# A change to a kernel

A Trainium2 kernel in raw Bass. Each change is traced through the code before it is run; then its result is given, and at the end why.

## The inputs

From the reference program:

~~~python
kernel_name = 'mk_recurrent_d1_jaxref_r4_51abd4'
~~~

The reference program's inputs, by name, type and shape:

~~~text
L0_attn_x: float32 [1, 2048, 512]
L0_attn_Wq: float32 [512, 2048]
L0_attn_bq: float32 [2048]
L0_attn_Wk: float32 [512, 512]
L0_attn_bk: float32 [512]
L0_attn_Wv: float32 [512, 512]
L0_attn_bv: float32 [512]
L0_attn_Wo: float32 [2048, 512]
L0_attn_bo: float32 [512]
L0_ffn_gate_w: float32 [32, 512]
L0_ffn_bias: float32 [32]
L0_ffn_w_gate: float32 [32, 256, 512]
L0_ffn_w_up: float32 [32, 256, 512]
L0_ffn_w_down: float32 [32, 512, 256]
L0_ffn_sg: float32 [256, 512]
L0_ffn_su: float32 [256, 512]
L0_ffn_sd: float32 [512, 256]
~~~

## The kernel

This version passes the check below. Parts that the changes do not touch are left out, as marked.

~~~python
from contextlib import ExitStack
import numpy as np
import concourse.bass as bass
from concourse import mybir
F32 = mybir.dt.float32
F32R = mybir.dt.float32r
BF16 = mybir.dt.bfloat16
U32 = mybir.dt.uint32
ACT = mybir.ActivationFunctionType
ALU = mybir.AluOpType
AX = mybir.AxisListType
P = 128
T, C = 2048, 512
HEADS, KV, HD = 16, 4, 128
G = HEADS // KV
E, K, CAP = 32, 6, 192
I = 256
NT, NC = T // P, C // P
TG, NG = 512, T // 512
# ... lines 20 to 26 left out
ROPED = HEADS + KV
UNITS = [4 * (r + 1) for r in range(NG)]
BEFORE = [sum(UNITS[:r]) for r in range(NG)]
HU = sum(UNITS)
PRING, NRING = 4, 8
C_ID, C_MASK, C_UPPER, C_ONES, C_ITEM, C_BASE = 0, 128, 256, 384, 512, 544
# ... lines 33 to 52 left out
def project(nc, ins, d, keep, block):
    with ExitStack() as ctx:
        sb = lambda n, s, dt=F32: ctx.enter_context(nc.sbuf_tensor(n, s, dt, align_bytes=64))
        sem = keep["semaphore"]
# ... lines 57 to 63 left out
        t1, row_out = sb("t1", [P, NG, TG]), sb("row_out", [P, 4, C])
# ... lines 65 to 82 left out
        wk, dk = sb("wk", [P, K, NT]), sb("dk", [P, K, NT])
        wsum, wrec = sb("wsum", [P, NT]), sb("wrec", [P, NT])
        scat = sb("scat", [P, K, NT], U32)
# ... lines 86 to 93 left out
        held = sb("held", [P, K, NT])
# ... lines 95 to 108 left out
        row_stored = [sem(f"row_stored{k}") for k in range(4)]
# ... lines 110 to 112 left out
        zero_ready, table_cleared, scattered = sem("zero_ready"), sem("table_cleared"), sem("scattered")
# ... lines 114 to 120 left out
        down_psum, down_evicted = sem("down_psum"), sem("down_evicted")
# ... lines 122 to 130 left out
        xv = ins["x"].rearrange("(n p) c -> p n c", p=P)
        xnv = d["xn"].rearrange("(n p) c -> p n c", p=P)
        @block.sync
        def _(sp):
            sp.dma_start(xn[:, 0:2, :], xv[:, 0:2, :]).then_inc(x_half_loaded, 16)
            sp.dma_start(xn[:, 2:4, :], xv[:, 2:4, :]).then_inc(x_loaded[0], 16)
            sp.dma_start(cst[:, :], ins["cst"]).then_inc(const_loaded, 16)
            sp.dma_start(wv[:, :, :], ins["wv"]).then_inc(wv_loaded, 16)
            for q in range(1, NG):
                sp.dma_start(xn[:, 4 * q:4 * q + 4, :], xv[:, 4 * q:4 * q + 4, :]).then_inc(x_loaded[q], 16)
            sp.dma_start(rope[:, :, :], ins["rope"]).then_inc(rope_loaded, 16)
            for b in range(2):
                sp.dma_start(w_raw[:, b, :], ins["wqk"][b]).then_inc(w_loaded[b], 16)
# ... lines 144 to 147 left out
            sp.dma_start(d["slot_token"].rearrange("(p n) o -> p (n o)", p=P), zero_u[:, :]).then_inc(table_cleared, 16)
            for t in range(NT):
                sp.wait_ge(v_evicted, t + 1)
                sp.dma_start(d["v"][t * P:(t + 1) * P, :], row_out[:, t % 4, :]).then_inc(row_stored[t % 4], 16)
            sp.wait_ge(xn_stored, 16 * NG)
            sp.wait_ge(xt_psum, NT)
            sp.dma_start(sgu, ins["sgu"]).then_inc(shared_loaded, 16)
            sp.dma_start(sdn, ins["sdn"]).then_inc(shared_loaded, 16)
            for u in range(NG):
                sp.sem_inc(rot_stored[u], 16)
            def store(n):
                for u in range(NG):
                    sp.wait_ge(rot_ready, 4 * n + u + 1)
                    sp.dma_start(d["qk"][bass.ds(n, 1), :, u * TG:(u + 1) * TG], t1[:, u:u + 1, :])\
                      .then_inc(rot_stored[u], 16)
            with sp.Fori(0, PAIRS - 1) as i:
                for b in range(2):
                    store(2 * i + b)
                    sp.dma_start(w_raw[:, b:b + 1, :], ins["wqk"][bass.ds(2 * i + b + 2, 1)].rearrange("a p c -> p a c"))\
                      .then_inc(w_loaded[b], 16)
            store(ROPED - 2)
            store(ROPED - 1)
# ... lines 170 to 172 left out
        def _(pool):
# ... lines 174 to 176 left out
            first, second, unit = (cst[0:2, C_ID + k:C_ID + k + 1].to_broadcast([2, C]) for k in (0, 1, C_ONES - C_ID))
# ... lines 178 to 182 left out
            def bias_rows(raw, top_row, parts):
                bias_link(parts[:, :], raw[:, :], unit, ALU.mult)
                bias_link(raw[:, :], raw[:, :], parts[:, :].bitcast(F32), ALU.subtract)
                bias_link(raw[:, :], raw[:, :], second, ALU.mult)
                bias_link(top_row[:, :], parts[:, :].bitcast(F32), first, ALU.mult)
# ... lines 188 to 192 left out
            for t in range(NT):
                for k in range(K):
                    pool.indirect_dma_start(
                        d["slot_token"], bass.IndirectOffsetOnAxis(ap=scat[:, k, t:t + 1], axis=0),
                        tok[:, t:t + 1], None, bounds_check=E * CAP - 1, oob_is_err=False).then_inc(scattered, 16)
# ... lines 198 to 201 left out
            for c in range(NC):
                one = slice(c, c + 1)
                pool.wait_ge(rot_ready, 8 * c + 48)
                nc.gpsimd.tensor_tensor(blocks(sgu_hi[:, one, :]), blocks(sgu[:, one, :]), ones.to_broadcast([P, 1, C // P, P]), ALU.mult)\
# ... lines 206 to 211 left out
            nc.gpsimd.tensor_tensor(blocks(sdn_hi), blocks(sdn), ones.to_broadcast([P, NI, C // P, P]), ALU.mult)\
# ... lines 213 to 216 left out
        def _(act):
            act.dma_start(gw[:, :, :], ins["gate_w"]).then_inc(gw_loaded, 16)
            act.dma_start(bv[:, :], ins["bv"].rearrange("a c -> (a c)").partition_broadcast(2)).then_inc(small_loaded, 16)
            act.dma_start(keep["bias_row"][:, :], ins["bo"].rearrange("a c -> (a c)").partition_broadcast(P)).then_inc(bias_loaded, 16)
            act.dma_start(ebias[:, :], ins["ebias"].partition_broadcast(P)).then_inc(small_loaded, 16)
            act.dma_start(tok[:, :], ins["tok"]).then_inc(tok_loaded, 16)
# ... lines 223 to 225 left out
            def transposed(t):
                act.wait_ge(xt_psum, t + 1)
                nc.scalar.activation(xt_hi[:, :, t * P:(t + 1) * P],
                                     p_t[:, t % 2, :].rearrange("p (c n) -> p c n", c=NC), ACT.Copy).then_inc(xt_hi_ready, 1)
                if t % 4 == 3 and t + 1 < NT:
                    deviation(t // 4 + 1)
            def logits(g):
                act.wait_ge(logits_psum, g + 1)
                nc.scalar.activation(t1[0:E, g, :], p_p[0:E, g, :], ACT.Copy).then_inc(logits_copied, 1)
            def value_rows(t):
                act.wait_ge(v_psum, t + 1)
                if t >= 4:
                    act.wait_ge(row_stored[t % 4], 16 * (t // 4))
                nc.scalar.activation(row_out[:, t % 4, :], p_v[:, t % 2, :], ACT.Copy).then_inc(v_evicted, 1)
            def weight_hi(b, count):
                act.wait_ge(w_loaded[b], 16 * count)
                nc.scalar.activation(w_hi[:, b, :], w_raw[:, b, 0:C], ACT.Copy).then_inc(w_hi_ready, 1)
            deviation(0)
            act.wait_ge(wv_loaded, 16)
            nc.scalar.activation(wv_hi[:, :, :], wv[:, :, :], ACT.Copy).then_inc(wv_hi_ready, 1)
            do = {"transpose": transposed, "logits": logits, "values": value_rows}
            for what, at in FRONT:
                do[what](at)
# ... lines 249 to 269 left out
            with act.Fori(0, PAIRS - 1) as i:
# ... lines 271 to 283 left out
            for g in range(NG):
                if g + 1 < NG:
                    silu(g + 1)
                for r in range(4):
                    t = 4 * g + r
                    act.wait_ge(down_psum, t + 1)
                    act.wait_ge(row_stored[t % 4], 16 * (4 + t // 4))
                    nc.scalar.activation(row_out[:, t % 4, :], p_v[:, t % 2, :], ACT.Copy).then_inc(down_evicted, 1)
                    act.wait_ge(down_evicted, t + 1)
                    act.dma_start(d["shared"][t * P:(t + 1) * P, :], row_out[:, t % 4, :]).then_inc(row_stored[t % 4], 16)
        @block.vector
        def _(dve):
# ... lines 296 to 318 left out
            for q in range(NG):
# ... lines 320 to 326 left out
                link(v.tensor_tensor(tmp[:, s], rstd[:, s], rstd[:, s], ALU.mult))
                link(v.tensor_tensor(tmp[:, s], tmp[:, s], var[:, s], ALU.mult))
                link(v.tensor_scalar(tmp[:, s], tmp[:, s], -0.5, 1.5, ALU.mult, ALU.add))
                link(v.tensor_tensor(rstd[:, s], rstd[:, s], tmp[:, s], ALU.mult))
                for t in range(4 * q, 4 * q + 4):
                    v.tensor_scalar(xn[:, t, :], xn[:, t, :], mv[:, t, 0:1], rstd[:, t:t + 1],
                                    ALU.subtract, ALU.mult).then_inc(xn_ready, 1)
# ... lines 334 to 357 left out
            dve.sem_inc(t2_done, 4)
# ... lines 359 to 362 left out
            v.scalar_tensor_tensor(ra, logit, -1.0, logit, ALU.mult, ALU.min).then_inc(na_ready, 1)
# ... lines 364 to 367 left out
            link(v.scalar_tensor_tensor(ra, ra, -1.0, hot(0), ALU.mult, ALU.mult))
# ... lines 369 to 373 left out
            link(v.tensor_tensor(rc, rc, rb, ALU.mult))
            link(v.tensor_tensor(ra, ra, rc, ALU.add))
            link(v.tensor_scalar(ra, ra, 0.5, None, ALU.mult))
# ... lines 377 to 387 left out
            for k in range(K):
# ... lines 389 to 391 left out
            for k in range(2, K - 1):
                link(v.tensor_tensor(rc, rc, hot(k), ALU.add))
            link(v.tensor_tensor(sel_b[:, :, :], rc, hot(K - 1), ALU.add))
# ... lines 395 to 399 left out
            for k in range(K):
                link(v.tensor_tensor(rc, hot(k), score, ALU.mult))
                link(v.tensor_reduce(wk[:, k, :], rc, AX.X, ALU.add))
            dve.wait_ge(pos_ready, 1)
            link(v.tensor_scalar(rb, p_pos, float(CAP), FAR, ALU.is_ge, ALU.mult))
            link(v.tensor_tensor(rb, p_pos, rb, ALU.add))
            link(v.tensor_tensor(rb, rb, cst[:, C_BASE:C_BASE + E].unsqueeze(1).to_broadcast([P, NT, E]), ALU.add))
            for k in range(K):
                link(v.tensor_tensor(rc, hot(k), rb, ALU.mult))
                link(v.tensor_reduce(dk[:, k, :], rc, AX.X, ALU.add))
            v.tensor_copy(scat[:, :, :], dk[:, :, :]).then_inc(route_ready, 1)
            def rotate(n, u, scale):
                dve.wait_ge(t2_done, 4 * n + u + 5)
                v.scalar_tensor_tensor(t1[:, u, :], t1[:, u, :], scale, t2[:, u, :],
                                       ALU.mult, ALU.add).then_inc(rot_ready, 1)
            def head(n, b, scale, more):
                for u in range(NG):
# ... lines 417 to 419 left out
                    v.scalar_tensor_tensor(t1[:, u, :], p_p[:, u, :], w_raw[:, b, C:C + 1], rope[:, 0, cols],
                                           ALU.add, ALU.mult)
                    v.scalar_tensor_tensor(t2[:, u, :], swapped[:, u % 2, :], scale, rope[:, 1, cols],
                                           ALU.mult, ALU.mult).then_inc(t2_done, 1)
                    if u:
                        rotate(n, u - 1, scale)
                    if u == 1 and more:
                        weight_lo(1 - b, n + 2)
                rotate(n, NG - 1, scale)
            dve.wait_ge(rope_loaded, 16)
            with dve.Fori(0, HEADS // 2) as i:
                head(2 * i, 0, QSCALE, True)
                head(2 * i + 1, 1, QSCALE, True)
            with dve.Fori(HEADS // 2, PAIRS - 1) as i:
# ... lines 434 to 437 left out
            for g in range(NG):
                for i in range(NI):
                    dve.wait_ge(silu_ready, NI * g + i + 1)
                    link(v.tensor_tensor(t1[:, i, :], t1[:, i, :], p_p[:, 2 + i, :], ALU.mult))
# ... lines 442 to 449 left out
            for k in range(2, K):
# ... lines 451 to 453 left out
            link(v.tensor_tensor(wk[:, :, :], wk[:, :, :], held[:, :, :], ALU.mult))
            for k in range(K):
                v.scalar_tensor_tensor(keep["weight"][:, k, :], wk[:, k, :], ROUTE_SCALE, wrec[:, :], ALU.mult, ALU.mult)
            link(v.tensor_copy(keep["slot"][:, :, :], dk[:, :, :]))
        @block.tensor
        def _(pe):
# ... lines 460 to 490 left out
            do = {"transpose": transposes, "logits": logits, "values": values}
            for what, at in FRONT:
                do[what](at)
# ... lines 494 to 516 left out
            with pe.Fori(0, PAIRS) as i:
# ... lines 518 to 548 left out
    return {"turned": rot_ready, "row_stored": row_stored, "scattered": scattered, "xn_stored": xn_stored, "wv_ready": wv_ready,
            "shared_ready": shared_ready, "down_psum": down_psum, "down_evicted": down_evicted, "bias_loaded": bias_loaded}
def attention_parts(nc, keep):
    with ExitStack() as ctx:
        sb = lambda n, s, dt=F32: ctx.enter_context(nc.sbuf_tensor(n, s, dt, align_bytes=64))
        m = {"prob": sb("prob", [P, HU * TG])}
        m |= {n: sb(n, [P, PRING, TG], F32R) for n in ("pt_hi", "pt_lo")}
        m |= {n: sb(n, [P, 2, TG]) for n in ("inv_cols", "head_out")}
        m |= {"mask": sb("mask", [P, TG]), "chunk_min": sb("chunk_min", [P, NRING, 4]), "row_min": sb("row_min", [P, NRING]),
              "chunk_sum": sb("chunk_sum", [P, NG, 4, NG])}
        m |= {n: sb(n, [P, NG, 4]) for n in ("row_sum", "inv_sum")}
    return m
def attend(nc, ins, d, keep, block, early, parts, mlp):
    JU = G * HU
    SRING, TRING = 5, 2
    LAG = 2
# ... lines 565 to 569 left out
    sem = keep["semaphore"]
# ... lines 571 to 576 left out
    v_hi, v_lo = (band(k).rearrange("p (n c) -> p n c", c=HD) for k in range(2))
    prob, pt_hi, pt_lo, inv_cols, head_out, mask, chunk_min, row_min, chunk_sum, row_sum, inv_sum = (
        parts[n] for n in ("prob", "pt_hi", "pt_lo", "inv_cols", "head_out", "mask", "chunk_min", "row_min", "chunk_sum", "row_sum",
                           "inv_sum"))
    cst = keep["cst"]
    ident, ones = cst[:, C_ID:C_ID + P], cst[:, C_ONES:C_ONES + P]
    p_s, p_t, p_o = keep["psum"][:, 0:5, :], keep["psum"][:, 5:7, :], keep["psum"][:, 7, :]
    mask_ready, diagonal_seen = sem("mask_ready"), sem("diagonal_seen")
    q_loaded = [sem(f"q_loaded{r}") for r in range(NG)]
    k_loaded = [sem(f"k_loaded{r}") for r in range(NG)]
    v_loaded = [sem(f"v_loaded{r}") for r in range(NG)]
    split_hi = sem("split_hi")
    q_split, k_split, v_split = sem("q_split"), sem("k_split"), sem("v_split")
    scores_ready, min_chain, min_ready, exp_done = sem("scores_ready"), sem("min_chain"), sem("min_ready"), sem("exp_done")
# ... lines 591 to 597 stand in the diff
    groups = [(g, r) for g in range(G) for r in range(NG)]
    def rows(g, r):
        return [(i, 16 * g + 4 * r + i, r + 1) for i in range(4)]
    def chunk_index(g, r, i, c):
        return HU * g + BEFORE[r] + i * (r + 1) + c
    def first_key(r, i, c):
        return TG * c - (TG // 2 if i == 0 and c == r > 0 else 0)
    def width(r, i, c):
        return (first_key(r, i, c + 1) if c < r else TG * r + P * (i + 1)) - first_key(r, i, c)
    def prob_at(r, i, key):
        return TG * (BEFORE[r] + i * (r + 1)) + key
    def unit_index(g, r, k):
        return HU * g + BEFORE[r] + k
    def first_row(r, k):
        return max(0, k - 4 * r)
    chunks = [(g, r, i, c) for g in range(G + 1) for r in range(NG) for i in range(4) for c in range(r + 1)]
    opening = [("chunk", *c) for c in chunks[:AHEAD - HOLD]]
# ... lines 615 to 623 stand in the diff
            want = min(want, JU) if u + 1 + AHEAD - HOLD < JU else u + 1 + AHEAD - HOLD
# ... lines 625 to 631 stand in the diff
        for j in range(KV):
            do(j, j < KV - 1)
    @block.sync
    def _(sp):
        def load(j, g, r):
            if g == 0:
                sp.wait_ge(k_split, 4 * j + r + 1)
                sp.dma_start(k_raw[:, r:r + 1, :], d["qk"][bass.ds(HEADS + j, 1), :, r * TG:(r + 1) * TG]
                             .rearrange("a p n -> p a n")).then_inc(k_loaded[r], 16)
            sp.wait_ge(q_split, 16 * j + 4 * g + r + 1)
            sp.dma_start(q_raw[:, r:r + 1, :], d["qk"][bass.ds(G * j + g, 1), :, r * TG:(r + 1) * TG]
                         .rearrange("a p n -> p a n")).then_inc(q_loaded[r], 16)
            if g == 0:
                sp.wait_ge(v_split, 4 * j + r + 1)
                sp.dma_start(v_raw[:, 4 * r:4 * r + 4, :],
                             d["v"].rearrange("(n p) c -> p n c", p=P)[:, 4 * r:4 * r + 4, bass.ds(j * HD, HD)])\
                  .then_inc(v_loaded[r], 16)
# ... lines 649 to 668 stand in the diff
            blocks = lambda m: m.rearrange("p (a b) -> p a b", b=P) if len(m.shape) == 2 else m
            nc.gpsimd.tensor_tensor(blocks(hi), blocks(raw), ones.unsqueeze(1).to_broadcast([P, TG // P, P]),
                                    ALU.mult).then_inc(split_hi, 1)
            pool.wait_ge(split_hi, count)
            nc.gpsimd.tensor_tensor(lo, raw, hi.bitcast(F32), ALU.subtract).then_inc(done, 1)
        for s in (q_split, k_split, v_split):
            pool.sem_inc(s, 4)
        pool.sem_inc(scores_ready, SCORE_CREDIT)
        pool.sem_inc(pv_done, PV_CREDIT)
# ... lines 678 to 683 stand in the diff
        for name in ("x_psum", "gu_ready", "gu_done", "y_done", "in_ready", "dn_ready"):
            pool.sem_inc(mlp[name], 2)
        for b in range(2):
            pool.sem_inc(mlp["stored"][b], 16)
        pool.sem_inc(mlp["y_evicted"], 1)
        pool.wait_ge(early["turned"], 4 * ROPED)
        pool.wait_ge(early["shared_ready"], NC + 1)
        with pool.Fori(0, KV) as j:
            at = [0]
            def nth():
                at[0] += 1
                return 24 * j + at[0]
            def queries(g, r):
                cols = slice(r * TG, (r + 1) * TG)
                pool.wait_ge(q_loaded[r], 64 * j + 16 * g + 16)
                pool.wait_ge(scores_ready, JU * j + HU * g - HU + BEFORE[r] + UNITS[r] + SCORE_CREDIT)
                split(q_hi[:, cols], q_lo[:, cols], q_raw[:, r, :], q_split, nth())
            def keys(r):
                cols = slice(r * TG, (r + 1) * TG)
                pool.wait_ge(k_loaded[r], 16 * j + 16)
                pool.wait_ge(scores_ready, JU * j + SCORE_CREDIT)
                split(k_hi[:, cols], k_lo[:, cols], k_raw[:, r, :], k_split, nth())
            def values(r):
                pool.wait_ge(v_loaded[r], 16 * j + 16)
                pool.wait_ge(pv_done, JU * j - UNITS[NG - 1] + 4 * r + 4 + PV_CREDIT)
# ... lines 709 to 717 left out
            for g, r in groups[NG:]:
# ... lines 719 to 721 left out
        pool.wait_ge(v_split, 4 * KV + 4)
        pool.wait_ge(index_loaded, 16)
        pool.wait_ge(early["xn_stored"], 16 * NG)
        for e in range(2):
            for h in range(2):
                pool.indirect_dma_start(token_rows[:, e, h, :], None, d["xn"],
                                        bass.IndirectOffsetOnAxis(ap=keep["index"][:, 2 * e + h:2 * e + h + 1], axis=0),
                                        bounds_check=T - 1, oob_is_err=False).then_inc(mlp["gathered"][e], 16)
        pool.wait_ge(scores_ready, JU * KV + SCORE_CREDIT)
        for e in range(2):
            whole = lambda m: m.rearrange("p c (u v) -> p (c u) v", v=P)
            pool.wait_ge(mlp["gu_loaded"][e], 16)
            nc.gpsimd.tensor_tensor(whole(mlp["gu_hi"][e]), whole(mlp["gu_raw"][:, e, :, :]),
                                    ones.unsqueeze(1).to_broadcast([P, NC * 2 * I // P, P]), ALU.mult).then_inc(split_hi, 1)
            pool.wait_ge(split_hi, 24 * KV + e + 1)
            nc.gpsimd.tensor_tensor(mlp["gu_lo"][e], mlp["gu_raw"][:, e, :, :], mlp["gu_hi"][e].bitcast(F32),
                                    ALU.subtract).then_inc(mlp["first_gu"], 1)
    @block.scalar
    def _(act):
        def head(j, more, begin=False):
            late = [] if begin else late_chunks()
            def exp(g, r, i, c):
                row, m, w = 16 * g + 4 * r + i, chunk_index(g, r, i, c), width(r, i, c)
                if c == 0:
                    act.wait_ge(min_ready, 64 * j + row + 1)
                at = prob_at(r, i, first_key(r, i, c))
                nc.scalar.activation(prob[:, at:at + w], p_s[:, m % SRING, 0:w], ACT.Exp,
                                     bias=row_min[:, row % NRING:row % NRING + 1], scale=-1.0,
                                     accum_out=chunk_sum[:, r, i, c:c + 1]).then_inc(exp_done, 1)
            def chunk(g, r, i, c):
                late.append((g, r, i, c))
# ... lines 753 to 791 stand in the diff
        for_each_head(act, head)
    @block.vector
    def _(dve):
        v = nc.vector
        dve.wait_ge(early["down_psum"], NT)
        v.memset(mask[:, 0:TG - P], 0.0).then_inc(mask_ready, 1)
        v.tensor_copy(mask[:, TG - P:TG], cst[:, C_MASK:C_MASK + P]).then_inc(mask_ready, 1)
        dve.wait_ge(mask_ready, 2)
        def head(j, more, begin=False):
            def chunk(g, r, i, c):
                m, row = chunk_index(g, r, i, c), 16 * g + 4 * r + i
                dve.wait_ge(scores_ready, JU * j + m + 1 + SCORE_CREDIT)
                s = p_s[:, m % SRING, 0:width(r, i, c)]
                least = row_min[:, row % NRING:row % NRING + 1]
# ... lines 806 to 811 left out
                if r == 0:
                    dve.sem_inc(diagonal_seen, 1)
                    masked(least, 3e38).then_inc(min_ready, 1)
                    return
                made = (HU - 2 * UNITS[0]) * (4 * j + g) + sum(4 * n + (n > 1) * 4 for n in range(1, r)) + i * (r + (r > 1))
                dve.wait_ge(min_chain, made + r)
                dve.sem_inc(diagonal_seen, 1)
# ... lines 819 to 821 left out
                masked(part, 3e38).then_inc(min_chain, 1)
                dve.wait_ge(min_chain, made + r + 1)
                v.tensor_reduce(least, chunk_min[:, row % NRING, 0:r + 1], AX.X, ALU.min).then_inc(min_ready, 1)
            def unit(g, r, k):
                m, x = unit_index(g, r, k), P * first_row(r, k)
                if k == 0:
                    inverse(g, r)
                dve.wait_ge(pt_hi_ready, JU * j + m + 1)
                v.tensor_tensor(pt_lo[:, m % PRING, x:TG], p_t[:, m % TRING, x:TG],
                                pt_hi[:, m % PRING, x:TG].bitcast(F32), ALU.subtract).then_inc(pt_ready, 1)
            def inverse(g, r):
                n = 4 * g + r
                dve.wait_ge(exp_done, JU * j + BEFORE[r] + HU * g + UNITS[r] + SRING)
                v.tensor_reduce(row_sum[:, r, :], chunk_sum[:, r, :, 0:r + 1], AX.X, ALU.add).then_inc(sum_chain, 1)
# ... lines 836 to 849 stand in the diff
        for_each_head(dve, head)
    @block.tensor
    def _(pe):
        def head(j, more, begin=False):
            waiting = []
            def chunk(g, r, i, c):
                m, w = chunk_index(g, r, i, c), width(r, i, c)
                if i == 0 and c == 0:
                    pe.wait_ge(q_split, 16 * j + 4 * g + r + 1 + 4)
                    if g % G == 0:
                        pe.wait_ge(k_split, 4 * j + g + r + 1 + 4)
                pe.wait_ge(exp_done, JU * j + m + 1)
                a, keys = slice((4 * r + i) * P, (4 * r + i + 1) * P), slice(first_key(r, i, c), first_key(r, i, c) + w)
# ... lines 863 to 866 left out
            def multiply(g, r, k):
                m, x = unit_index(g, r, k), P * first_row(r, k)
                if g == 0 and k % 4 == 0 and k // 4 == r:
                    pe.wait_ge(v_split, 4 * j + r + 1 + 4)
                if k == 0:
                    pe.wait_ge(out_ready, 16 * j + 4 * g + r + 2)
                pe.wait_ge(pt_ready, JU * j + m + 1 + TRING)
                last = three_passes(nc, p_o[:, x:TG], v_hi[:, k, :], v_lo[:, k, :],
                                    pt_hi[:, m % PRING, x:TG], pt_lo[:, m % PRING, x:TG], k == 0, k == UNITS[r] - 1)
                last.then_inc(pv_done, 1)
            def unit(g, r, k):
                m = unit_index(g, r, k)
                pe.wait_ge(pt_ready, JU * j + m + 1)
                for i in range(first_row(r, k), 4):
                    if k == 0:
                        pe.wait_ge(exp_done, JU * j + chunk_index(g, r, i, r) + 1 + SRING)
                    at = prob_at(r, i, k * P)
                    last = nc.tensor.transpose(p_t[:, m % TRING, i * P:(i + 1) * P], prob[:, at:at + P], ident)
                last.then_inc(bank_filled, 1)
                waiting.append((g, r, k))
                if len(waiting) > LAG:
                    multiply(*waiting.pop(0))
# ... lines 889 to 895 stand in the diff
                multiply(*waiting.pop(0))
        head(0, True, begin=True)
        pe.wait_ge(early["down_evicted"], NT)
        for_each_head(pe, head)
    return {"bank_filled": (bank_filled, JU * KV), "pv_done": (pv_done, JU * KV + PV_CREDIT), "out_ready": (out_ready, 16 * KV + 2),
            "out_stored": [(s, 16 + 16 * KV * len(groups) // 2) for s in out_stored]}
def turn(nc, tick, source, turned, n):
    nc.gpsimd.wait_ge(turned, n + 1)
    nc.gpsimd.tensor_tensor(tick[:, :], source[0:1, 0:1], source[0:1, 0:1], ALU.mult).then_inc(turned, 1)
def expert_parts(nc, keep):
    sem = keep["semaphore"]
    both = lambda n: [sem(f"{n}{b}") for b in range(2)]
    band = lambda k: keep["bands"][:, k, :]
    m = {"index": keep["index"], "rows": keep["rows_raw"][0:HALF, :].rearrange("p (b h c) -> p b h c", b=2, h=2),
         "gu_raw": keep["pair_raw"][:, :, :].rearrange("p b (c n) -> p b c n", c=NC)}
# ... lines 911 to 914 left out
    with ExitStack() as ctx:
        sb = lambda n, s, dt=F32: ctx.enter_context(nc.sbuf_tensor(n, s, dt, align_bytes=64))
        m |= {"dn_raw": sb("dn_raw", [P, 2, NI, C]), "et": sb("et", [P, 2, NC, 2, CAP], F32R), "sums": sb("sums", [P, 2, 2, NI * CAP]),
# ... lines 918 to 924 left out
    m |= {n: both(n) for n in ("gathered", "gu_loaded", "dn_loaded", "stored")}
# ... lines 926 to 939 left out
    def round_tokens(act, e, b):
        act.wait_ge(m["x_psum"], e + 1 + CR)
        nc.scalar.activation(et[:, b, :, 0, :].rearrange("p (u v) n -> p u v n", u=2),
                             p_x[:, :, 0:2 * CAP].rearrange("p u (v n) -> p u v n", v=2), ACT.Copy).then_inc(m["et_hi_ready"], 1)
    def rest_of_tokens(dve, e, b):
# ... lines 945 to 948 left out
    m |= {"turn_tokens": turn_tokens, "round_tokens": round_tokens, "rest_of_tokens": rest_of_tokens}
    return m
def experts(nc, ins, d, keep, block, early, attention, mlp, mix):
    index, rows, gu_raw, gu_hi, gu_lo, dn_raw, dn_hi, dn_lo, et, sums, low, silu, inner, in_hi, in_lo = (
        mlp[n] for n in ("index", "rows", "gu_raw", "gu_hi", "gu_lo", "dn_raw", "dn_hi", "dn_lo", "et", "sums", "low", "silu", "inner",
                         "in_hi", "in_lo"))
    rows_out, wo_raw, wo_hi, wo_lo, p_x, p_gu, p_y = (mlp[n] for n in ("rows_out", "wo_raw", "wo_hi", "wo_lo", "p_x", "p_gu", "p_y"))
    gathered, gu_loaded, dn_loaded, stored = (mlp[n] for n in ("gathered", "gu_loaded", "dn_loaded", "stored"))
    wo_loaded, wo_hi_ready, wo_ready, gu_hi_ready, gu_ready, dn_hi_ready, dn_ready = (
        mlp[n] for n in ("wo_loaded", "wo_hi_ready", "wo_ready", "gu_hi_ready", "gu_ready", "dn_hi_ready", "dn_ready"))
    x_psum, et_ready, gu_done, low_copied, gate_summed, up_summed = (
        mlp[n] for n in ("x_psum", "et_ready", "gu_done", "low_copied", "gate_summed", "up_summed"))
    silu_ready, inner_ready, in_hi_ready, in_ready, y_done, y_evicted = (
        mlp[n] for n in ("esilu_ready", "inner_ready", "in_hi_ready", "in_ready", "y_done", "y_evicted"))
# ... lines 963 to 965 left out
    def _(sp):
        def load(e, b):
            sp.wait_ge(gu_ready, e - 1)
            sp.dma_start(gu_raw[:, b, :, :], ins["wgu"][bass.ds(e, 1)].rearrange("e p c n -> p (e c) n")).then_inc(gu_loaded[b], 16)
        sp.wait_ge(*attention["bank_filled"])
        sp.dma_start(wo_raw[:, :, :], ins["wo"][:, HEADS - 1:HEADS, :]).then_inc(wo_loaded, 16)
        for b in range(2):
            sp.wait_ge(mlp["first_gu"], b + 1)
            load(2 + b, b)
        sp.wait_ge(wo_ready, 1)
        sp.dma_start(wo_raw[:, :, :], ins["wo"][:, 0:1, :]).then_inc(wo_loaded, 16)
        with sp.Fori(1, E // 2 - 1) as i:
            for b in range(2):
                load(2 * i + b + 2, b)
            sp.wait_ge(wo_ready, i + 1)
            sp.dma_start(wo_raw[:, :, :], ins["wo"][:, bass.ds(i, 1), :]).then_inc(wo_loaded, 16)
        for k in range(4):
            sp.wait_ge(early["row_stored"][k], 16 * 8)
        for b in range(2):
            sp.wait_ge(*attention["out_stored"][b])
# ... lines 986 to 989 left out
        for b in range(2):
            sp.dma_start(mix["shared"][:, b, :], d["shared"][b * P:(b + 1) * P, :]).then_inc(mix["shared_loaded"][b], 16)
            sp.dma_start(mix["x"][:, b, :], ins["x"][b * P:(b + 1) * P, :]).then_inc(mix["x_loaded"][b], 16)
    @block.gpsimd
    def _(pool):
        pool.sem_inc(mix["s_done"], CR)
        for e in range(E):
            b = e % 2
            if e + 2 < E:
                pool.wait_ge(x_psum, e + 1 + CR)
                for h in range(2):
                    at = 2 * (e + 2) + h
                    pool.indirect_dma_start(rows[:, b, h, :], None, d["xn"],
                                            bass.IndirectOffsetOnAxis(ap=index[:, at:at + 1], axis=0),
                                            bounds_check=T - 1, oob_is_err=False).then_inc(gathered[b], 16)
            pool.wait_ge(dn_hi_ready, e + 1)
            nc.gpsimd.tensor_tensor(dn_lo[:, b, :, :], dn_raw[:, b, :, :], dn_hi[:, b, :, :].bitcast(F32),
                                    ALU.subtract).then_inc(dn_ready, 1)
            if e == 0:
                for b in range(2):
                    pool.wait_ge(*attention["out_stored"][b])
# ... lines 1011 to 1016 left out
    def _(act):
        def weights(e, b):
            act.wait_ge(gu_loaded[b], 8 * (e - b) + 16)
            act.wait_ge(gu_done, e + 1)
            nc.scalar.activation(gu_hi[b], gu_raw[:, b, :, :], ACT.Copy).then_inc(gu_hi_ready, 1)
# ... lines 1022 to 1024 left out
        def lows(e, b):
            act.wait_ge(gu_done, e + 1 + CR)
            act.wait_ge(up_summed, e)
            nc.scalar.activation(low[:, :, :, :], p_gu[:, :, :, CAP:2 * CAP], ACT.Copy).then_inc(low_copied, 1)
        def evict(e, b):
            act.wait_ge(y_done, e + 1 + CR)
            act.wait_ge(stored[b], 8 * (e - b) + 16)
            nc.scalar.activation(rows_out[:, b, :, :], p_y[0:HALF, :, :], ACT.Copy).then_inc(y_evicted, 1)
        def store(e, b):
            act.wait_ge(y_evicted, e + 1 + 1)
            act.dma_start(d["expert"].rearrange("(e p h) c -> e p h c", h=2, p=HALF)[bass.ds(e, 1)]
                          .rearrange("e p h c -> p (e h) c"), rows_out[:, b, :, :]).then_inc(stored[b], 16)
        def down_weights(e, b):
            act.wait_ge(dn_loaded[b], 8 * (e - b) + 16)
            act.wait_ge(y_done, e + 1)
            nc.scalar.activation(dn_hi[:, b, :, :], dn_raw[:, b, :, :], ACT.Copy).then_inc(dn_hi_ready, 1)
        def load_down(e, b):
            act.wait_ge(dn_ready, e + 1)
            act.dma_start(dn_raw[:, b, :, :], ins["wdn"][bass.ds(e, 1)].rearrange("e p c n -> p (e c) n")).then_inc(dn_loaded[b], 16)
        def project_weights(h, count):
            act.wait_ge(wo_loaded, 16 * count)
            nc.scalar.activation(wo_hi[:, bass.ds(h, 1), :], wo_raw[:, :, :], ACT.Copy).then_inc(wo_hi_ready, 1)
        def step(e, b, weights_ahead, tokens_ahead):
            lows(e, b)
            if tokens_ahead:
                mlp["round_tokens"](act, e + 1, 1 - b)
# ... lines 1051 to 1054 left out
            store(e - 1, 1 - b)
# ... lines 1056 to 1059 left out
        act.wait_ge(*attention["pv_done"])
        down_weights(0, 0)
        lows(0, 0)
        mlp["round_tokens"](act, 1, 1)
# ... lines 1064 to 1068 left out
        with act.Fori(0, PAIRS) as i:
# ... lines 1070 to 1079 left out
        store(E - 2, 0)
        mix["round_heads"](act, 1, 1)
        evict(E - 1, 1)
        store(E - 1, 1)
    @block.vector
    def _(dve):
        v = nc.vector
        def weights(e, b):
            dve.wait_ge(gu_hi_ready, e - 1)
            v.tensor_tensor(gu_lo[b], gu_raw[:, b, :, :], gu_hi[b].bitcast(F32), ALU.subtract).then_inc(gu_ready, 1)
# ... lines 1090 to 1094 left out
        def gate(e, b):
            dve.wait_ge(silu_ready, e + 1)
            dve.wait_ge(up_summed, e + 1)
            v.tensor_tensor(inner[:, b, :], silu[:, b, :], sums[:, b, 1, :], ALU.mult).then_inc(inner_ready, 1)
# ... lines 1099 to 1104 left out
        def step(e, b, weights_ahead, tokens_ahead):
            add(e, b)
            if tokens_ahead:
                mlp["rest_of_tokens"](dve, e + 1, 1 - b)
# ... lines 1109 to 1112 left out
        with dve.Fori(0, PAIRS) as i:
# ... lines 1114 to 1119 left out
    def _(pe):
# ... lines 1121 to 1142 left out
        def step(e, b, tokens_ahead):
            gate_up(e, b)
            if tokens_ahead:
                mlp["turn_tokens"](pe, e + 1, 1 - b)
            down(e - 1, 1 - b)
        pe.wait_ge(mlp["first_gu"], 1)
        gate_up(0, 0)
        mlp["turn_tokens"](pe, 1, 1)
        pe.wait_ge(*attention["out_ready"])
        pe.wait_ge(mlp["first_gu"], 2)
        with pe.Fori(0, PAIRS) as i:
# ... lines 1154 to 1159 left out
def mix_parts(nc, keep):
    sem = keep["semaphore"]
# ... lines 1162 to 1167 left out
    with ExitStack() as ctx:
        sb = lambda n, s, dt=F32: ctx.enter_context(nc.sbuf_tensor(n, s, dt, align_bytes=64))
        m["chosen"] = sb("chosen", [P, 2, K, C])
# ... lines 1171 to 1174 left out
    def round_heads(act, t, b):
        act.wait_ge(m["o_loaded"][b], 8 * (t - b) + 16)
        act.wait_ge(m["s_done"], t + 1)
        nc.scalar.activation(m["o_hi"][b], m["o_raw"][:, b, :, :], ACT.Copy).then_inc(m["o_hi_ready"], 1)
    m["round_heads"] = round_heads
    return m
def combine(nc, ins, d, keep, out, block, early, mlp, m):
# ... lines 1182 to 1189 left out
    wo_hi, wo_lo = mlp["wo_hi"], mlp["wo_lo"]
# ... lines 1191 to 1194 left out
    def _(sp):
        def load_heads(t, b):
            sp.wait_ge(o_ready, t + 1)
            sp.dma_start(o_raw[:, b, :, :], d["o"][bass.ds(t, 1)].rearrange("a p h n -> p (a h) n")).then_inc(o_loaded[b], 16)
        def load_shared(t, b):
            sp.wait_ge(mix_chain, K * (t - 2) + 1)
            sp.dma_start(shared[:, b, :], d["shared"][bass.ds(t * P, P), :]).then_inc(shared_loaded[b], 16)
        def load_x(t, b):
            sp.wait_ge(result_ready, t - 1 + BANKS)
            sp.dma_start(x[:, b, :], ins["x"][bass.ds(t * P, P), :]).then_inc(x_loaded[b], 16)
        def store(t, b):
            sp.wait_ge(result_ready, t + 1 + BANKS)
            sp.dma_start(out[bass.ds(t * P, P), :], result[:, b, :]).then_inc(written[b], 16)
        def step(t, b, heads_ahead):
# ... lines 1209 to 1211 left out
            store(t, b)
# ... lines 1213 to 1215 left out
        with sp.Fori(0, NT // 2 - 2) as i:
# ... lines 1217 to 1220 left out
        for b in range(2):
            store(NT - 2 + b, b)
# ... lines 1223 to 1225 left out
    def _(pool):
        pool.sem_inc(turned, 1)
        pool.wait_ge(cleared, 2)
        for b in range(2):
            pool.wait_ge(mlp["stored"][b], 16 * (E // 2) + 16)
        with pool.Fori(0, NT // 2) as i:
            for b in range(2):
                pool.wait_ge(slot_ready, 2 * i + b + 1)
                turn(nc, tick, keep["cst"], turned, 2 * i + b)
                for k in range(K):
                    pool.indirect_dma_start(chosen[:, b, k, :], None, d["expert"],
                                            bass.IndirectOffsetOnAxis(ap=slot[:, b, k:k + 1], axis=0),
                                            bounds_check=E * CAP - 1, oob_is_err=False).then_inc(chosen_loaded[b], 16)
    @block.scalar
    def _(act):
        def gates(t, b):
            act.wait_ge(mix_chain, K * t + K)
            nc.scalar.activation(gate[:, b, :], mixed[:, b, :], ACT.Silu).then_inc(gate_ready, 1)
        with act.Fori(0, NT // 2 - 1) as i:
# ... lines 1245 to 1250 left out
    def _(dve):
# ... lines 1252 to 1255 left out
        def blend(t, b):
            dve.wait_ge(shared_loaded[b], 8 * (t - b) + 16)
            dve.wait_ge(chosen_loaded[b], 8 * K * (t - b) + 16 * K)
            dve.wait_ge(weight_ready, t + 1)
            for k in range(K):
                if k:
                    dve.wait_ge(mix_chain, K * t + k)
                v.scalar_tensor_tensor(mixed[:, b, :], chosen[:, b, k, :], weight[:, b, k:k + 1],
                                       mixed[:, b, :] if k else shared[:, b, :], ALU.mult, ALU.add).then_inc(mix_chain, 1)
        def next_slots(t, b):
            if not (isinstance(t, int) and t < 2):
                dve.wait_ge(mix_chain, K * (t - 1))
            v.tensor_copy(weight[:, b, :], keep["weight"][:, :, bass.ds(t, 1)].rearrange("p k t -> p (k t)")).then_inc(weight_ready, 1)
            v.tensor_copy(slot[:, b, :], keep["slot"][:, :, bass.ds(t, 1)].rearrange("p k t -> p (k t)")).then_inc(slot_ready, 1)
        def finish(t, b, bank):
# ... lines 1271 to 1275 left out
            v.tensor_tensor(result[:, b, :], result[:, b, :], gate[:, b, :], ALU.mult).then_inc(end_chain, 1)
# ... lines 1277 to 1286 left out
        dve.wait_ge(early["bias_loaded"], 16)
        dve.sem_inc(o_ready, CR)
        dve.sem_inc(result_ready, BANKS)
        for b in range(2):
            dve.sem_inc(written[b], 16)
        rest_of_heads(0, 0)
        dve.wait_ge(mlp["dn_ready"], E + CR)
# ... lines 1294 to 1297 left out
        with dve.Fori(0, NT // BANKS - 1) as i:
# ... lines 1299 to 1303 left out
    def _(pe):
        with pe.Fori(0, NT // BANKS) as i:
# ... lines 1306 to 1313 left out
def build(nc, ins, out):
    d = {
        "xn": nc.dram_tensor("xn_rows", (T, C), F32).ap(),
        "qk": nc.dram_tensor("qk_heads", (ROPED, P, T), F32).ap(),
        "v": nc.dram_tensor("v_rows", (T, KV * HD), F32).ap(),
        "o": nc.dram_tensor("o_heads", (NT, P, HEADS, P), F32).ap(),
        "inv": nc.dram_tensor("inverse_sums", (KV * G * NG, TG), F32).ap(),
        "slot_token": nc.dram_tensor("slot_token", (E * CAP, 1), U32).ap(),
        "expert": nc.dram_tensor("expert_rows", (E * CAP, C), F32).ap(),
        "shared": nc.dram_tensor("shared_rows", (T, C), F32).ap(),
    }
    with ExitStack() as ctx:
        sb = lambda n, s, dt=F32: ctx.enter_context(nc.sbuf_tensor(n, s, dt, align_bytes=64))
        keep = {"cst": sb("cst", [P, C_END]), "slot": sb("slot", [P, K, NT], U32), "weight": sb("weight", [P, K, NT]),
                "slot_now": sb("slot_now", [P, 2, K], U32), "weight_now": sb("weight_now", [P, 2, K]), "tick": sb("tick", [1, 1]),
                "index": sb("index", [HALF, 2 * E], U32)}
        keep["bias_row"] = sb("bias_row", [P, C])
        keep |= {"pair_raw": sb("pair_raw", [P, 2, NG * TG]), "rows_raw": sb("rows_raw", [P, NT * HD]),
                 "psum": ctx.enter_context(nc.psum_tensor("banks", [P, 8, 512], F32)),
                 "semaphore": lambda n: ctx.enter_context(nc.semaphore(n))}
        block = ctx.enter_context(nc.Block())
        early = project(nc, ins, d, keep, block)
        nc.disable_value_cache = True
        keep |= {"bands": sb("bands", [P, 4, T], F32R), "left": sb("left", [P, T], F32R), "right": sb("right", [P, T + 2], F32R)}
        parts, mlp, mix = attention_parts(nc, keep), expert_parts(nc, keep), mix_parts(nc, keep)
        attention = attend(nc, ins, d, keep, block, early, parts, mlp)
        experts(nc, ins, d, keep, block, early, attention, mlp, mix)
        combine(nc, ins, d, keep, out, block, early, mlp, mix)
def lay_out(L0_attn_x, L0_attn_Wq, L0_attn_bq, L0_attn_Wk, L0_attn_bk, L0_attn_Wv, L0_attn_bv, L0_attn_Wo,
# ... lines 1343 to 1346 left out
    wq = np.asarray(L0_attn_Wq).reshape(C, G, KV, HD).transpose(2, 1, 0, 3).reshape(HEADS, C, HD)
    wk = np.asarray(L0_attn_Wk).reshape(C, KV, HD).transpose(1, 0, 2)
    w = np.concatenate([wq, wk])[:, :, split]
    bq = np.asarray(L0_attn_bq).reshape(G, KV, HD).transpose(1, 0, 2).reshape(HEADS, HD)
    b = np.concatenate([bq, np.asarray(L0_attn_bk).reshape(KV, HD)])[:, split]
# ... lines 1352 to 1357 left out
    return {
# ... lines 1359 to 1366 left out
        "wgu": a(np.concatenate([rows(L0_ffn_w_gate), rows(L0_ffn_w_up)], axis=3)),
        "wdn": a(rows(L0_ffn_w_down)),
# ... lines 1369 to 1374 left out
def kernel(**inputs):
# ... lines 1376 to 1379 left out
    ins = {n: nc.dram_tensor(f"in_{n}", v.shape, mybir.dt.from_np(v.dtype), kind="ExternalInput").ap()
           for n, v in arrays.items()}
    out = nc.dram_tensor("out", (T, C), F32, kind="ExternalOutput").ap()
    build(nc, ins, out)
    r = run_bass_kernel_spmd(nc, [{f"in_{n}": v for n, v in arrays.items()}], core_ids=[0])
    return r.results[0]["out"].reshape(1, T, C)
~~~

## The check

Each version is built for the chip and then run in the instruction-level simulator with its race detector on. The run must end, and the outputs must be finite and agree with the reference within bounds. A version can fail by a data race, a semaphore race, a deadlock, NaN or inf, wrong values, a read of memory that it has not written, or a refusal by the build. The simulator fills memory that was never written with NaN and refuses most reads of bytes that still belong to an earlier tile.

## Change 1, to the kernel above

~~~diff
--- before.py
+++ after.py
@@ -591,7 +591,7 @@
     bank_filled, pt_hi_ready, pt_ready = sem("bank_filled"), sem("pt_hi_ready"), sem("pt_ready")
     sum_chain, inv_ready, inv_stored = sem("sum_chain"), sem("inv_ready"), sem("inv_stored")
     cols_loaded = [sem(f"cols_loaded{b}") for b in range(2)]
-    pv_done, out_ready = sem("pv_done"), sem("out_ready")
+    pv_done, out_ready, scaled = sem("pv_done"), sem("out_ready"), sem("scaled")
     index_loaded = sem("index_loaded")
     out_stored = [sem(f"out_stored{b}") for b in range(2)]
     SCORE_CREDIT, PV_CREDIT = HU, 16
@@ -615,9 +615,11 @@
     def turns(more):
         made = AHEAD - HOLD
         for u, (g, r, k) in enumerate((g, r, k) for g, r in groups for k in range(UNITS[r])):
+            yield "unit", g, r, k
             if k == LAG - 1 and (g, r) != groups[0]:
-                yield "out", *groups[NG * g + r - 1], 0
-            yield "unit", g, r, k
+                yield "out", *groups[NG * g + r - 1]
+            if k == LAG and (g, r) != groups[0]:
+                yield "scale", *groups[NG * g + r - 1]
             if not more and u == JU - OPENING:
                 yield ("experts",)
             want = u + 1 + AHEAD - HOLD + sum(u >= a for a in EXTRA)
@@ -625,7 +627,8 @@
             for c in chunks[made:want] if more or made < JU else []:
                 yield "chunk", *c
             made = max(made, want)
-        yield "out", *groups[-1], 0
+        yield "out", *groups[-1]
+        yield "scale", *groups[-1]
     def late_chunks():
         return chunks[AHEAD - HOLD - EXP_LAG:AHEAD - HOLD]
     def for_each_head(engine, do):
@@ -649,20 +652,41 @@
         sp.wait_ge(early["wv_ready"], 2)
         for k in range(4):
             sp.wait_ge(early["row_stored"][k], 16 * 4)
-        with sp.Fori(0, KV) as j:
-            for r in range(NG):
-                load(j, 0, r)
-            for g, r in groups[NG:]:
-                load(j, g, r)
-        sp.wait_ge(early["scattered"], 16 * NT * K)
-        sp.dma_start(keep["index"].rearrange("p (e h) -> p e h", h=2), d["slot_token"].rearrange("(e p h) o -> p e (h o)", e=E, h=2)).then_inc(index_loaded, 16)
-        sp.wait_ge(q_split, 16 * KV + 4)
-        sp.wait_ge(k_split, 4 * KV + 4)
-        for e in range(2):
-            sp.dma_start(mlp["gu_raw"][:, e, :, :], ins["wgu"][e]).then_inc(mlp["gu_loaded"][e], 16)
-        sp.wait_ge(bank_filled, JU * KV - HU + UNITS[0])
-        for e in range(2):
-            sp.dma_start(mlp["dn_raw"][:, e, :, :], ins["wdn"][e]).then_inc(mlp["dn_loaded"][e], 16)
+        def spread_sums(n):
+            sp.wait_ge(inv_ready, n + 1)
+            sp.dma_start(d["inv"][n:n + 1, :].rearrange("a (p i) -> p (a i)", i=4), inv_sum[:, n % NG, :]).then_inc(inv_stored, 16)
+        def fetch_sums(n):
+            sp.wait_ge(inv_stored, 16 * (n + 1 + NG))
+            sp.wait_ge(scaled, n + 1)
+            sp.dma_start(inv_cols[:, n % 2, :], d["inv"][n:n + 1, :].rearrange("a n -> (a n)").partition_broadcast(P))\
+              .then_inc(cols_loaded[n % 2], 16)
+        def store(n):
+            j, (g, r) = n // 16, groups[n % 16]
+            sp.wait_ge(scaled, n + 1 + 2)
+            sp.dma_start(d["o"][4 * r:4 * r + 4, :, KV * g + j:KV * g + j + 1, :].rearrange("i p a q -> p i (a q)"),
+                         head_out[:, n % 2, :].rearrange("p (i q) -> p i q", i=4)).then_inc(out_stored[n % 2], 16)
+        STRIPS, LEAD = 16 * KV, 6
+        for n in range(LEAD):
+            load(n // 16, *groups[n % 16])
+        for n in range(STRIPS):
+            spread_sums(n)
+            fetch_sums(n)
+            if n + LEAD < STRIPS:
+                load((n + LEAD) // 16, *groups[(n + LEAD) % 16])
+            if n:
+                store(n - 1)
+            if n == STRIPS - NG - 1:
+                sp.wait_ge(early["scattered"], 16 * NT * K)
+                sp.dma_start(keep["index"].rearrange("p (e h) -> p e h", h=2), d["slot_token"].rearrange("(e p h) o -> p e (h o)", e=E, h=2)).then_inc(index_loaded, 16)
+                sp.wait_ge(q_split, 16 * KV + 4)
+                sp.wait_ge(k_split, 4 * KV + 4)
+                for e in range(2):
+                    sp.dma_start(mlp["gu_raw"][:, e, :, :], ins["wgu"][e]).then_inc(mlp["gu_loaded"][e], 16)
+            if n == STRIPS - NG:
+                sp.wait_ge(bank_filled, JU * KV - HU + UNITS[0])
+                for e in range(2):
+                    sp.dma_start(mlp["dn_raw"][:, e, :, :], ins["wdn"][e]).then_inc(mlp["dn_loaded"][e], 16)
+        store(STRIPS - 1)
     @block.gpsimd
     def _(pool):
         def split(hi, lo, raw, done, count):
@@ -678,6 +702,7 @@
         pool.sem_inc(exp_done, SRING)
         pool.sem_inc(pt_ready, TRING)
         pool.sem_inc(out_ready, 2)
+        pool.sem_inc(scaled, 2)
         pool.sem_inc(inv_stored, 16 * NG)
         for b in range(2):
             pool.sem_inc(out_stored[b], 16)
@@ -753,39 +778,21 @@
                 if len(late) > EXP_LAG:
                     exp(*late.pop(0))
             def unit(g, r, k):
-                m, x, n = unit_index(g, r, k), P * first_row(r, k), NG * g + r
+                m, x = unit_index(g, r, k), P * first_row(r, k)
                 act.wait_ge(bank_filled, JU * j + m + 1)
                 act.wait_ge(pv_done, JU * j + m - PRING + 1 + PV_CREDIT)
                 nc.scalar.activation(pt_hi[:, m % PRING, x:TG], p_t[:, m % TRING, x:TG], ACT.Copy)\
                   .then_inc(pt_hi_ready, 1)
                 if late and m + AHEAD >= JU and not (more and m + AHEAD - HOLD >= JU):
                     exp(*late.pop(0))
-                if k == 1:
-                    spread_sums(n)
-                if k == LAG and n:
-                    store(n - 1)
-                if k == min(4, UNITS[r] - 1):
-                    fetch_sums(n)
-            def spread_sums(n):
-                g, r = groups[n]
-                act.wait_ge(inv_ready, 16 * j + n + 1)
-                nc.scalar.dma_start(d["inv"][bass.ds(16 * j + n, 1), :].rearrange("a (p i) -> p (a i)", i=4),
-                                    inv_sum[:, r, :]).then_inc(inv_stored, 16)
-            def fetch_sums(n):
-                act.wait_ge(inv_stored, 16 * (16 * j + n + 1 + NG))
-                act.wait_ge(out_ready, 16 * j + n + 1)
-                nc.scalar.dma_start(inv_cols[:, n % 2, :], d["inv"][bass.ds(16 * j + n, 1), :]
-                                    .rearrange("a n -> (a n)").partition_broadcast(P)).then_inc(cols_loaded[n % 2], 16)
-            def store(n):
-                g, r = groups[n]
-                act.wait_ge(out_ready, 16 * j + n + 1 + 2)
-                nc.scalar.dma_start(d["o"][4 * r:4 * r + 4, :, bass.ds(KV * g + j, 1), :].rearrange("i p a q -> p i (a q)"),
-                                    head_out[:, n % 2, :].rearrange("p (i q) -> p i q", i=4)).then_inc(out_stored[n % 2], 16)
-            do = {"chunk": chunk, "unit": unit, "out": lambda *_: None, "experts": lambda: mlp["round_tokens"](act, 0, 0)}
+            def out(g, r):
+                n = 4 * g + r
+                act.wait_ge(pv_done, JU * j + unit_index(g, r, UNITS[r] - 1) + 1 + PV_CREDIT)
+                act.wait_ge(out_stored[n % 2], 16 * (8 * j + n // 2) + 16)
+                nc.scalar.activation(head_out[:, n % 2, :], p_o, ACT.Copy).then_inc(out_ready, 1)
+            do = {"chunk": chunk, "unit": unit, "out": out, "scale": lambda *_: None, "experts": lambda: mlp["round_tokens"](act, 0, 0)}
             for what, *at in opening if begin else turns(more):
                 do[what](*at)
-            if not begin:
-                store(len(groups) - 1)
         head(0, True, begin=True)
         for k in range(4):
             act.wait_ge(early["row_stored"][k], 16 * 8)
@@ -836,14 +843,14 @@
                 dve.wait_ge(sum_chain, 16 * j + n + 1)
                 dve.wait_ge(inv_stored, 16 * (16 * j + n + 1))
                 v.reciprocal(inv_sum[:, r, :], row_sum[:, r, :]).then_inc(inv_ready, 1)
-            def out(g, r, _):
+            def scale(g, r):
                 n = 4 * g + r
                 dve.wait_ge(cols_loaded[n % 2], 16 * (8 * j + n // 2 + 1))
-                dve.wait_ge(pv_done, JU * j + unit_index(g, r, UNITS[r] - 1) + 1 + PV_CREDIT)
-                dve.wait_ge(out_stored[n % 2], 16 * (8 * j + n // 2) + 16)
-                v.tensor_tensor(head_out[:, n % 2, :].rearrange("p (i q) -> p i q", i=4), p_o.rearrange("p (i q) -> p i q", i=4),
-                                inv_cols[:, n % 2, :].rearrange("p (q i) -> p i q", i=4), ALU.mult).then_inc(out_ready, 1)
-            do = {"chunk": chunk, "unit": unit, "out": out, "experts": lambda: mlp["rest_of_tokens"](dve, 0, 0)}
+                dve.wait_ge(out_ready, 16 * j + n + 1 + 2)
+                by_tile = head_out[:, n % 2, :].rearrange("p (i q) -> p i q", i=4)
+                v.tensor_tensor(by_tile, by_tile, inv_cols[:, n % 2, :].rearrange("p (q i) -> p i q", i=4), ALU.mult).then_inc(scaled, 1)
+            do = {"chunk": chunk, "unit": unit, "out": lambda *_: None, "scale": scale,
+                  "experts": lambda: mlp["rest_of_tokens"](dve, 0, 0)}
             for what, *at in opening if begin else turns(more):
                 do[what](*at)
         head(0, True, begin=True)
@@ -889,7 +896,7 @@
             def first_tokens():
                 pe.wait_ge(exp_done, JU * KV + SRING)
                 mlp["turn_tokens"](pe, 0, 0)
-            do = {"chunk": chunk, "unit": unit, "out": lambda *_: None, "experts": first_tokens}
+            do = {"chunk": chunk, "unit": unit, "out": lambda *_: None, "scale": lambda *_: None, "experts": first_tokens}
             for what, *at in opening if begin else turns(more):
                 do[what](*at)
             while waiting:
~~~

### Trace

1. The diff in order.
 - `scaled` is a new semaphore.
 - `turns`: `unit` comes first, `out` of the previous strip follows at k = 1, a new `scale` at k = 2, and both end a head.
 - SP: `Fori` becomes 64 unrolled strips doing `spread_sums`, `fetch_sums`, `load` with LEAD 6, and `store`; the index, `gu_raw` and `dn_raw` loads sit at n = 59 and 60.
 - Pool: credit 2 on `scaled`.
 - ACT: its three DMA helpers go; `out` copies `p_o` (bank 7) to `head_out[:, n % 2]` and increments `out_ready`.
 - DVE: `out` becomes an in-place `scale` of `head_out` by `inv_cols`, incrementing `scaled`.
 - PE: a no-op entry for `scale`.

2. Constants: UNITS = 4, 8, 12, 16; BEFORE = 0, 4, 12, 24; HU = 40, JU = 160, LAG = 2; 16 strips per head, 64 in all. A global strip is N = 16j + 4g + r, so `inv_sum[:, n % NG]` on SP is the slot r that DVE writes. `j, (g, r) = n // 16, groups[n % 16]` and `KV * g + j` give the old `d["o"]` column. The slices keep the shapes of the removed DMAs.

3. Bank 7. Does ACT read `p_o` while PE writes it? PE pops the last multiply of strip N-1 at `unit` k = 1 of strip N; ACT's `out` waits `pv_done` for `unit_index(g, r, UNITS[r] - 1) + 1 + PV_CREDIT`, the final product. PE's next write is `multiply(N, 0)` at k = 2, behind `pe.wait_ge(out_ready, 16 * j + 4 * g + r + 2)`: with credit 2, that is N outs. For N = 1 the value is 3, one real out. The Trainium skill's PSUM page makes two engines in one bank and quadrant an error; here each side waits on the other's completion, and DVE no longer touches the bank.

4. `head_out`. ACT writes slot n % 2 after `out_stored[n % 2]` reaches 16·(N//2) + 16: N = 0 needs 16, the credit; N = 2 needs 32, store 0 landed; N = 63 needs 512, 31 stores plus credit. DVE waits `out_ready >= N + 3`, this strip's copy. `store(n)` waits `scaled >= n + 3`, this strip's scale. So copy, scale, store and next copy form a chain. ACT's write is 4-byte SBUF from PSUM, and DVE's two inputs both start at partition 0.

5. `inv_cols` and `inv_sum`. `fetch_sums(n)` waits `scaled >= n + 1`: n = 0 and 1 pass on credit; n = 2 needs 3, strip 0 scaled, which frees the slot. `inv_stored >= 16·(n + 5)` covers credit 64 plus n + 1 spreads, so the DRAM row has landed before it is read and only one spread is in flight. DVE's `inverse(N)` waits 16·(N + 1), meaning spread N-4 landed. `cols_loaded[n % 2]` has one DMA in flight, because fetch n + 2 needs scale n. `out_stored` is equally serial. On the DMA page a shared semaphore is dangerous only with two transfers in flight on it, so no partial count can mislead.

6. Can `scaled` be met by another increment? Pool adds 2 before its head loop; DVE's first scale needs scores from Pool's splits, so the credit comes first. Each later wait has DVE as its only source.

7. SP is now one serial queue: can `load` arrive too late? The prologue loads 0 to 5. load(4) waits `q_split >= 5`, one real split; strips 0 to 3 split without any score, since `scores_ready` already holds credit 40. A middle trip, N = 30: load(30) follows spread(24), which needs DVE `unit` k = 0 of strip 24. Any six strips hold at least 52 units, whereas `prob` holds 40 chunks, so score chunks lead units by no more than that; the load is reached before PE asks for it. The exact `AHEAD` is on left-out lines, but this bound needs none.

8. Head boundary. At n = 14 load(20) needs `q_split` through strip 16, and store(13) follows it. Pool may stand in `values(r)` on `pv_done` of strip 15. That strip's products need out(14), which needs store(12), issued at n = 13. load(21) at n = 15 comes after fetch(15), so DVE's `scale` at the head's end is not behind it. Pool's left-out order can hold strip 17's split behind at most products of strip 15; those need nothing later from SP. No cycle is found.

9. Could ACT's new `out` lock against PE? ACT has just passed `bank_filled` for unit (N, 1). The product that follows needs `pt_ready` of a unit already behind DVE in strip N-1, which ACT fed earlier. DVE's `scale(N-1)` at k = 2 needs fetch(N-1), whose own demand is scale(N-3). Progress is strictly backward.

10. End of attention. At n = 59 SP waits for 64 splits; strip 63's split needs scores through strip 59, done before spread(59) passes. At n = 60 `bank_filled >= 604` is the transposes of strip 60's four units, reachable with out(59) after store(57). The old waits on `k_split` and `scattered` remain before the same loads. The value of `OPENING` is left out, so the `experts` position is taken no earlier than one strip group from the end; the index load then precedes it.

11. Removed with ACT's final `store`: ACT's knowledge that DVE had finished reading `inv_cols`. Can an expert write by ACT or SP land there? `prob` occupies the first 80 KiB of that region; `dn_raw` and `et` lie inside it. SP loads `wo_raw` only after store(63), hence after `scaled` 66, and `project_weights` waits `wo_loaded`. Pool waits `out_stored` at e = 0. Full addresses are on left-out lines; the printed ones give no overlap. The returned `out_ready` is used by PE for bank 7, and ACT's copy satisfies that.

12. Weighing: every producer and consumer pair has a counted wait, and the serial SP order shows no cycle. The riskiest new access is DVE's in-place write of `head_out` between ACT's copy and SP's store; `dve.wait_ge(out_ready, 16 * j + n + 1 + 2)` and `sp.wait_ge(scaled, n + 1 + 2)` close it. The residual risk is a deadlock through left-out lead constants. The forecast is a pass.

Verdict before the run: it passes the check (chance of passing: 81 in 100).

### Result

The version failed with a data race.

~~~text
RaceCondition: Single-core race (core 0)
WRITE(inv_cols) without proper synchronization with prior op READ(row_out) that updates row_stored0 to 128, but this WRITE only waited on row_stored0 >= 112. Both are SDMA packets (numbered per (queue, engine) ring, over the whole run, in the order their producers registered them): prior is packets on HWDGE queue of Activation (qActDynamicHW) engines 0,1,2,3,4,5,6,7,8,9,10,11,12,13,14,15 (#17 on engine 0); current is packets on HWDGE queue of SP (qSPDynamicHW) engines 0,1,2,3,4,5,6,7,8,9,10,11,12,13,14,15 (#146 on engine 0): different DMA queues, and nothing but a waited semaphore orders packe [cut]
Prior Instruction I-870 : ACT DMACopy wait:S[down_evicted]>=13 out=[dt.float32@shared_rows_set+786432:[[512, 128], [1, 512]]] in=[dt.float32@row_out_set:[[2048, 128], [1, 512]]] queue=qActDynamicHW mode=Copy oob_is_err=True cce_op=AluOpType.bypass single_packet=False ant_dge_precooked=True  update:S[row_stored0]+=16
Current Instruction I-2442 :  SP DMACopy wait:S[scaled]>=1 out=[dt.float32@inv_cols_set:[[1024, 128], [1, 512]]] in=[dt.float32@inverse_sums_set:[[0, 128], [1, 512]]] queue=qSPDynamicHW mode=Copy oob_is_err=True cce_op=AluOpType.bypass single_packet=False ant_dge_precooked=True  update:S[cols_loaded0]+=16
  Fi
~~~

## Trying a fix

The message, cut at its end, sets SP's `fetch_sums` write of `inv_cols` (I-2442, `scaled` >= 1) against ACT's earlier store of `row_out` slot 0 (I-870, t = 12, `row_stored0` to 128). The two tensors share bytes. The inherited 112 is ACT's `16 * (4 + t // 4)` wait for t = 12. ACT still waits 16 * 8 after its opening chunks; the change moved the fetch off ACT to SP, whose printed wait is `16 * 4`. `inv_ready` carries no proof: strip 0's `exp` instructions likely precede ACT's wait. The repair can show SP all eight increments of each `row_stored` before `fetch_sums(0)`. Between the prologue loads and the strips is chosen, so those loads stay early; one wait covers all later fetches. `head_out` is first written by ACT behind its own wait.

~~~diff
--- before.py
+++ after.py
@@ -669,4 +669,6 @@
         for n in range(LEAD):
             load(n // 16, *groups[n % 16])
+        for k in range(4):
+            sp.wait_ge(early["row_stored"][k], 16 * 8)
         for n in range(STRIPS):
             spread_sums(n)
~~~

Each `row_stored` receives four value stores and four shared stores, so 128 is its full count and SP then knows every read of `row_out` has ended. ACT issues those stores before its opening chunks and they need nothing from the attention loads, so no cycle arises. The remaining risk is another access that lost ACT's ordering, such as an expert tensor over `inv_cols`, or a deadlock behind left-out constants; the printed waits suggest neither. Chance of passing: 77 in 100.

The patched version passed the check.

The run confirms the cure within the simulator's check; the patched version was not run on a chip. The patch orders SP behind all eight stores per slot while keeping the six prologue loads ahead of the wait. It gives up one overlap: `spread_sums(0)`, which writes no SBUF, also waits. "ACT issues those stores" holds only for the four shared stores of each slot; SP issues the four value stores itself and already waits `16 * 4` for them. The order of strip 0's `exp` instructions was a guess resting on left-out constants.

## Why change 1 failed

What decides the case is that nothing orders DMAs of the SP and ACT queues against each other except a waited completion semaphore; the message says so, and the Trainium skill's DMA page names the full count as the proof that a transfer has landed. Before the change these bytes were protected by program order on ACT: `act.wait_ge(early["row_stored"][k], 16 * 8)` stood ahead of `for_each_head(act, head)`, which issued the fetches.

A chip would be exposed too: the broadcast could overwrite rows not yet read out. By then the store has probably finished, so actual corruption is likely rare; not run.

The trace in hindsight. Step 5 went wrong. It checked `inv_cols` only against its own earlier strips; it accepted that "n = 0 and 1 pass on credit" and did not ask who held those bytes before strip 0. Step 11 looked at later reuse only. Step 12's "every producer and consumer pair has a counted wait" is therefore false, and the residual risk was not only a deadlock.

Step 1 listed the removed ACT helpers, but not the waits that stood before them. Both were in view: the ACT wait for `16 * 8` is unchanged context in the diff, and so is SP's `sp.wait_ge(early["row_stored"][k], 16 * 4)`. `project` also closes its stack, which frees `row_out`, before `attention_parts` allocates.

Step 8's "No cycle is found" rests partly on order it could not count; step 7 equates the 40-chunk `prob` ring with a lead bound without showing it. The failing run stopped at the race, but the patched version, which adds only the four waits, passed, so neither gap hid a deadlock.

To carry over. When DMAs move to another issuing engine, list every wait the old engine had passed before them, including those guarding earlier tenants of the reused SBUF. For each ordering that a moved DMA still needs, show that it reaches the new engine before that DMA is issued, by a wait there or through a chain of waited semaphores.
